# A change to a kernel

A Trainium2 kernel in raw Bass. Each change is traced through the code before it is run; then its result is given, and at the end why.

## The inputs

The reference program's inputs, by name, type and shape:

~~~text
L0_attn_input_seq_embs: float32 [1, 2048, 256]
L0_attn_Wq: float32 [256, 256]
L0_attn_Wk: float32 [256, 256]
L0_attn_Wv: float32 [256, 256]
L0_ffn_w_ln1: float32 [256]
L0_ffn_wq: float32 [256, 256]
L0_ffn_bq: float32 [256]
L0_ffn_wk: float32 [256, 256]
L0_ffn_bk: float32 [256]
L0_ffn_wv: float32 [256, 256]
L0_ffn_bv: float32 [256]
L0_ffn_wo: float32 [256, 256]
L0_ffn_w_ln2: float32 [256]
L0_ffn_w_router: float32 [256, 8]
L0_ffn_w_gate_e: float32 [8, 256, 176]
L0_ffn_w_up_e: float32 [8, 256, 176]
L0_ffn_w_down_e: float32 [8, 176, 256]
L0_ffn_w_sh_gate: float32 [256, 704]
L0_ffn_w_sh_up: float32 [256, 704]
L0_ffn_w_sh_down: float32 [704, 256]
L0_ffn_w_sh_eg: float32 [256, 1]
~~~

## The kernel

This version passes the check below. Parts that the changes do not touch are left out, as marked.

~~~python
from contextlib import ExitStack
import concourse.bass as bass
from concourse import mybir
P = 128
T, D = 2048, 256
H, HD = 16, 16
NT = T // P
CH = 512
NCH = T // CH
KC = D // P
G = 4
NG = H // G
NEXP, MOE_I, SH_I = 8, 176, 704
I_ALL = NEXP * MOE_I + SH_I
NIC = -(-I_ALL // P)
NR = NEXP + 1
LN_EPS, RMS_EPS = 1e-5, 1e-6
THETA = 1000000.0
NEG = -1e30
VC = HD + 1
KROWS = 3 * HD
F32 = mybir.dt.float32
F32R = mybir.dt.float32r
BF16 = mybir.dt.bfloat16
ALU = mybir.AluOpType
ACT = mybir.ActivationFunctionType
AX = mybir.AxisListType
C_ID, C_MMAX, C_MST, C_MA = 0, 128, 256, 384
C_COS = C_MA + H * H
C_SIN = C_COS + NT * 16
C_KEY = C_SIN + NT * 32
C_ALL = C_KEY + NEXP
UNITS = [(g, c) for g in range(NG) for c in (range(NCH) if g < NG - 1 else reversed(range(NCH)))]
NU = len(UNITS)
def score_pieces():
    out = []
    for u, (g, c) in enumerate(UNITS):
        for r in range(CH // P):
            keys = P * (CH // P * c + r + 1)
            for b in range(-(-keys // CH)):
                w = min(CH, keys - b * CH)
                diagonal = (b + 1) * CH >= keys
                for pairs in ([[0, 1]] if 2 * w <= CH else [[0], [1]]):
                    for e in range(2):
                        out.append((u, r, pairs, e, b * CH, w, diagonal))
    return out
PIECES = score_pieces()
STEPS = [(u, kb) for u, (g, c) in enumerate(UNITS) for kb in range(CH // P * (c + 1))]
NS = len(STEPS)
UNIT_FIRST = [STEPS.index((u, 0)) for u in range(NU)]
UNIT_LAST = [s - 1 for s in UNIT_FIRST[1:]] + [NS - 1]
PIECE_END = [max(i for i, p in enumerate(PIECES) if p[0] == u) + 1 for u in range(NU)]
GAPS, LEAD = 3, 4
def first_key_column(s):
    u, kb = STEPS[s]
    return max(0, kb * P - UNITS[u][1] * CH)
def pieces_by_gap():
    cost = [p[5] * len(p[2]) + 100 for p in PIECES]
    share = [0.25, 0.25, 0.5]
    given = [[0] * GAPS for _ in range(NS)]
    i, owed = len(PIECES), 0.0
    for s in reversed(range(NS)):
        for gap in reversed(range(GAPS)):
            given[s][gap] = i
            owed += RATE * share[gap] * 4 * (CH - first_key_column(s))
            while i and (owed > 0):
                if s > UNIT_FIRST[PIECES[i - 1][0]] - LEAD:
                    owed = min(owed, 0.0)
                    break
                i -= 1
                owed -= cost[i]
    return i, given
RATE = 1.1
AHEAD, GIVEN = pieces_by_gap()
MAX_STEP = [-1 if AHEAD >= e else next(s for s in range(NS) if GIVEN[s][-1] >= e) for e in PIECE_END]
def block_program(nc, x, wproj, bqkv, wln, wo, wr, wmoe, consts, sel, out, sq, sa, sx, sn, sc):
    xv = x.rearrange("(t p) d -> p t d", p=P)
    outv = out.rearrange("(t p) d -> p t d", p=P)
    with ExitStack() as ctx:
        def sb(name, shape, dt, stack=ctx):
            return stack.enter_context(nc.sbuf_tensor(name, shape, dt))
        def ps(name, shape, dt=F32, stack=ctx):
            return stack.enter_context(nc.psum_tensor(name, shape, dt))
        def sem(name):
            return ctx.enter_context(nc.semaphore(name))
        res = sb("res", [P, NT, D], F32)
        cst = sb("cst", [P, C_ALL], F32)
        identb = sb("identb", [P, P], BF16)
        mmaxb = sb("mmaxb", [P, P], BF16)
        mstb = sb("mstb", [P, P], BF16)
        lnw = sb("lnw", [P, 2, KC], F32)
        bias = sb("bias", [P, 3 * D], F32)
        zb = sb("zb", [P, CH], BF16)
        ident = cst[:, C_ID:C_ID + P]
        mask_a = cst[:, C_MA:C_MA + H * H].rearrange("p (h g) -> p h g", h=H)
        s2 = ExitStack()
        qs = [sb("qs0", [P, 2, 2, T], F32R, s2)]
        ks = [sb("ks0", [P, 2, T], F32R, s2)]
        v = sb("v", [P, NT, H, VC], F32, s2)
# ... lines 100 to 117 left out
        nmt = sb("nmt", [P, 2, CH // P, 8], F32R, s12)
        nmr = sb("nmr", [8, 2, CH], F32, s12)
        osb = sb("osb", [P, CH], F32, s12)
# ... lines 121 to 179 left out
        lt = sb("lt", [P, 4, NR], F32, s3)
        rt = {n: sb(f"rt_{n}", [P, 4, NEXP], F32, s3) for n in ("d", "e", "p", "is", "key", "oh1", "oh2", "p2", "oh")}
        rs4 = {n: sb(f"rs_{n}", [P, 4], F32, s3) for n in ("mx", "sum", "rec", "m1", "k1", "m2", "k2")}
        sg = sb("sg", [P, 4], F32, s3)
        cw = sb("cw", [P, 4, NR], F32, s3)
        cwr = sb("cwr", [P, 2, 4, NR], F32, s3)
        s3.close()
        p1 = ExitStack()
        tp = ps("tp", [P, CH], F32, p1)
        qt = ps("qt", [P, 4, P], F32, p1)
        pqk = [ps(f"pqk{i}", [P, CH], F32, p1) for i in range(2)]
        pva = [ps(f"pva{i}", [P, CH], F32, p1) for i in range(2)]
        pka = [ps(f"pka{i}", [P, CH], F32, p1) for i in range(2)]
        p1.close()
        p2 = ExitStack()
        mx = [ps(f"mx{i}", [P, CH], F32, p2) for i in range(2)]
        st = [ps(f"st{i}", [P, 2, CH], F32, p2) for i in range(2)]
        o = ps("o", [P, CH], F32, p2)
        misc = ps("misc", [P, CH], F32, p2)
        p2.close()
        p3 = ExitStack()
        pg = [ps(f"pg{i}", [P, CH], F32, p3) for i in range(2)]
        pu = [ps(f"pu{i}", [P, CH], F32, p3) for i in range(2)]
        pc = ps("pc", [P, CH], F32, p3)
        py = [ps(f"py{i}", [P, CH], F32, p3) for i in range(2)]
        side = ps("side", [P, CH], F32, p3)
        p3.close()
        x_in = sem("x_in")
# ... lines 208 to 243 left out
        stk_in = [sem(f"stk_in{i}") for i in range(2)]
        mx_ready = sem("mx_ready")
        mx_read = sem("mx_read")
        nm_step = sem("nm_step")
        nm_ready = sem("nm_ready")
        nt_ready = sem("nt_ready")
        bn = sem("bn")
        nr_ready = sem("nr_ready")
# ... lines 252 to 257 left out
        o_read = sem("o_read")
        ot_ready = sem("ot_ready")
        o_rec = sem("o_rec")
        ctx_ready = sem("ctx_ready")
# ... lines 262 to 312 left out
        def tiles(eng, step):
            for m in range(2):
                step(m, 0)
                step(m, 1)
            with eng.Fori(2, NT // 2 - 1) as m:
                step(m, 0)
                step(m, 1)
            step(NT // 2 - 1, 0)
            step(NT // 2 - 1, 1)
        def at_least(tile, n):
            return not isinstance(tile, int) or tile >= n
        def at_most(tile, n):
            return not isinstance(tile, int) or tile <= n
        misc_uses = {}
        for u in range(NU):
            misc_uses.setdefault(MAX_STEP[u] + 1 if MAX_STEP[u] >= 0 else -1, []).append(("neg", u))
        for u in range(NU):
            misc_uses.setdefault(UNIT_LAST[u] + 1, []).append(("ctx", u))
        misc_order = [use for s in range(-1, NS + 2) for use in misc_uses.get(s, [])]
        MAXIMA, EXPS, SUMS = 4, 5, 6
        A_STEPS = {0: 0, 1: 1, 2: 2, 3: 3, MAXIMA: 5, EXPS: 8, SUMS: 9}
        a_steps = {}
        for t in range(NT):
            base = t * (NS // NT)
            for kind, step in A_STEPS.items():
                a_steps.setdefault(base + step, []).append((kind, t))
        OUTPUT = {1: "y_copy", 2: "out_a", 3: "out_b"}
        PREPARE = {4: "turn_ctx0", 5: "turn_ctx1", 6: "proj_a", 7: "proj_b", 9: "normalise", 10: "turn_h0",
                   11: "turn_h1", 12: "logits", 13: "turn_logits", 14: "softmax", 15: "top2", 16: "turn_comb"}
        PREP_ORDER = [PREPARE[k] for k in sorted(PREPARE)]
        BANKED = ("turn_ctx0", "turn_ctx1", "proj_a", "proj_b", "turn_h0", "turn_h1", "logits", "turn_logits",
                  "turn_comb", "out_a", "out_b")
        def side_plan():
            plan = [(-1, w, 0) for w in PREP_ORDER]
            for c in range(NCH + 1):
                for ic in range(NIC):
                    if c >= 1 and ic in OUTPUT:
                        plan.append((c * NIC + ic, OUTPUT[ic], c - 1))
                    if c + 1 < NCH and ic in PREPARE:
                        plan.append((c * NIC + ic, PREPARE[ic], c + 1))
            return plan
        SIDE = side_plan()
        side_use = {(w, c): n for n, (w, c) in enumerate((w, c) for _, w, c in SIDE if w in BANKED)}
        M3 = NCH * NIC
        MS_AFTER = 3
        def run_side(step, do):
            for at, w, c in SIDE:
                if at == step:
                    do(w, c)
        block = ctx.enter_context(nc.Block())
        @block.sync
        def _(sp):
# ... lines 365 to 372 left out
            def qk_out(m, par):
                sp.wait_ge(q_lo, 2 * m + par + 1)
                for piece, src in ((0, sth), (1, stl)):
                    sp.dma_start(sq[piece].rearrange("(c p) n -> p c n", p=P)[:, :, bass.ds((2 * m + par) * P, P)],
                                 src[:, par, :, :].bitcast(F32)).then_inc(sq_out[par], 16)
            def step(m, par):
                t = 2 * m + par
                if at_least(t, 1):
                    if par:
                        qk_out(m, 0)
                    else:
                        qk_out(m - 1, 1)
                sp.wait_ge(e_a, t + 1)
                sp.dma_start(sa[bass.ds(t, 1), :, :].rearrange("a p n -> p (a n)"), asb[:, par, :]).then_inc(sa_out[par], 16)
# ... lines 387 to 393 left out
            def load_stack(g):
                for dst, base, order in ((qs, 0, (0, 0, 1)), (ks, D, (0, 1, 0))):
                    for b, piece in enumerate(order):
                        src = sq[piece][base + 64 * g:base + 64 * g + 64, :].rearrange("(s e d) n -> e d s n", s=2, e=2)
                        for e in range(2):
                            rows = slice(KROWS * e + HD * b, KROWS * e + HD * b + HD)
                            into = qs[g % 2][rows, :, e, :] if dst is qs else ks[g % 2][rows, :, :]
                            sp.dma_start(into.bitcast(F32), src[e]).then_inc(stk_in[g % 2], 16)
            sp.wait_ge(k_ones[0], 1)
            load_stack(0)
            sp.wait_ge(k_ones[1], 1)
            load_stack(1)
            def load_a(t):
                if t >= 2:
                    sp.wait_ge(a_done, t - 1)
                sp.dma_start(ain[:, t % 2, :], sa[t]).then_inc(a_in[t % 2], 16)
            sp.wait_ge(sx_out, 16)
            sp.wait_ge(v_done, NT)
            sp.wait_ge(mm_ka, NT)
            load_a(0)
            load_a(1)
            next_a = 2
            for s in range(-1, NS + 3):
                for kind, u in misc_uses.get(s - 1, []) if s > -1 else []:
                    g, c = UNITS[u]
                    if kind == "neg":
                        sp.wait_ge(nr_ready, u + 1)
                        sp.dma_start(sn[u], nmr[:, u % 2, :]).then_inc(nr_out[u % 2], 16)
                        sp.wait_ge(nr_out[u % 2], 16 * (u // 2 + 1))
                        for e in range(2):
                            sp.dma_start(qs[g % 2][2 * KROWS:2 * KROWS + 2, :, e, c * CH:(c + 1) * CH].bitcast(F32),
                                         sn[u, 4 * e:4 * e + 4, :].rearrange("(a b) n -> a b n", a=2)).then_inc(nr_in[u % 4], 16)
                for u in range(NU):
                    if s == UNIT_LAST[u] + 3:
                        g, c = UNITS[u]
                        sp.wait_ge(ctx_ready, u + 1)
                        sp.dma_start(sc[:, 4 * c:4 * c + 4, 64 * g:64 * g + 64], ctxs[:, u % 2, :, :]).then_inc(ctx_out[u % 2], 16)
                        if u % NCH == NCH - 1 and g + 2 < NG:
                            sp.wait_ge(av_done, UNIT_LAST[u] + 1)
                            load_stack(g + 2)
                if next_a < NT and s == (next_a - 1) * (NS // NT):
                    load_a(next_a)
                    next_a += 1
            sp.wait_ge(att_end, 4)
            for i in range(2):
                sp.wait_ge(ctx_out[i], 16 * NU // 2)
            for i in range(4):
                sp.wait_ge(nr_in[i], 32 * NU // 4)
            sp.dma_start(woraw[:, :, :], wo.rearrange("(k p) n -> p k n", p=P)).then_inc(ws_in, 16)
            sp.dma_start(wrraw[:, :, :], wr.rearrange("(k p) n -> p k n", p=P)).then_inc(ws_in, 16)
            def load_chunk(c):
                if c >= 1:
                    sp.wait_ge(sd_read, side_use["turn_h1", c - 1] + 1)
                sp.dma_start(ctxin[:, :, :], sc[:, 4 * c:4 * c + 4, :]).then_inc(cx_in, 16)
                sp.dma_start(xin[:, :, :], sx[:, 4 * c:4 * c + 4, :]).then_inc(xr_in, 16)
# ... lines 449 to 464 left out
        def _(pool):
            pool.memset(half[:, :], -0.5).then_inc(half_set, 1)
            pool.memset(v[:, :, :, HD:VC], 1.0).then_inc(v_ones, 1)
            pool.memset(qs[0][:, :, :, :].bitcast(F32), 0.0).then_inc(q_zero[0], 1)
            pool.wait_ge(half_set, 1)
            pool.wait_ge(v_ones, 1)
# ... lines 471 to 473 left out
            for c in range(NCH):
                t4 = slice(4 * c, 4 * c + 4)
                pool.wait_ge(stats, c + 1)
                pool.tensor_scalar(tmpr[:, t4], mv[:, t4, 1], LN_EPS, None, ALU.add).then_inc(rs_step, 1)
                pool.wait_ge(rs_step, 4 * c + 1)
                pool.tensor_tensor(rstd[:, t4], tmpr[:, t4], half[:, :], ALU.pow).then_inc(rs_ln, 4)
# ... lines 480 to 483 left out
                pool.wait_ge(rs_step, 4 * c + 3)
                pool.tensor_scalar(tmpr[:, t4], tmpr[:, t4], RMS_EPS, None, ALU.add).then_inc(rs_step, 1)
                pool.wait_ge(rs_step, 4 * c + 4)
                pool.tensor_tensor(rms1[:, t4], tmpr[:, t4], half[:, :], ALU.pow).then_inc(rs_rms, 4)
# ... lines 488 to 512 left out
            for i in range(2):
                pool.wait_ge(sa_out[i], 16 * (NT // 2))
                pool.wait_ge(sq_out[i], 32 * (NT // 2))
            pool.memset(qs[1][:, :, :, :].bitcast(F32), 0.0).then_inc(q_zero[1], 1)
            pool.wait_ge(q_zero[1], 1)
            pool.memset(ks[1][96:128, :, :].bitcast(F32), 1.0).then_inc(k_ones[1], 1)
            pool.wait_ge(k_ones[1], 1)
            def products(t, m, par):
                pool.wait_ge(a_in[par], 16 * (m + 1))
                if at_least(t, 1):
                    pool.wait_ge(a_log, t)
                for b in range(4):
                    n = 4 * (b + 1)
                    q = ain[:, par, 4 * b * HD:4 * (b + 1) * HD].rearrange("p (h d) -> p h d", d=HD)
                    k = ain[:, par, D:D + n * HD].rearrange("p (g d) -> p g d", d=HD)
                    last = pool.tensor_tensor(qkp[b][:, :, :, :], q.unsqueeze(2).broadcast_to([P, 4, n, HD]),
                                              k.unsqueeze(1).broadcast_to([P, 4, n, HD]), ALU.mult)
                last.then_inc(a_prod, 1)
            TREE_ALL = 4 + 13 + 1
# ... lines 532 to 598 left out
            def mean_squares(c):
                pool.wait_ge(sq_done, c + 1)
                pool.tensor_scalar(msq1[:, :], msq[:, :], 1.0 / D, RMS_EPS, ALU.mult, ALU.add).then_inc(ms_step, 1)
                pool.wait_ge(ms_step, c + 1)
                pool.tensor_tensor(rms2[:, :], msq1[:, :], half3[:, :], ALU.pow).then_inc(r2_ready, 1)
                rt4 = res[:, 4 * c:4 * c + 4, :]
                pool.tensor_tensor(rt4, rt4, x1[:, :, :], ALU.add).then_inc(res_x1, 1)
# ... lines 606 to 614 left out
        def _(act):
            for n in range(3):
                if n < 2:
                    act.wait_ge(w_scaled, n + 1)
                act.activation(wh[:, :, n * CH:(n + 1) * CH], wraw[:, :, n * CH:(n + 1) * CH], ACT.Copy).then_inc(w_hi, 1)
            def hi_of_x(t, par):
                act.wait_ge(tp_ready, t + 1)
                if at_least(t, 2):
                    act.wait_ge(mm_ka, t - 1)
                act.activation(xh[:, par, :, :], tp[:, 0:KC * P].rearrange("p (k n) -> p k n", k=KC), ACT.Copy).then_inc(x_hi, 1)
            def hi_of_q(m, par):
                t = 2 * m + par
                act.wait_ge(qt_ready, t + 1)
                if at_least(m, 1):
                    act.wait_ge(sq_out[par], 32 * m)
                act.activation(sth[:, par, :, :], qt[:, :, :], ACT.Copy).then_inc(q_hi, 1)
            hi_of_x(0, 0)
            act.wait_ge(rs_rms, 4)
            def step(m, par):
# ... lines 634 to 639 left out
                if at_least(t, 2):
                    act.wait_ge(roped, t - 1)
                act.activation(qksb[:, par, :], pqk[par][:, :], ACT.Copy, scale=scale).then_inc(e_qk, 1)
                act.wait_ge(mm_va, t + 1)
                if at_least(t, 2):
# ... lines 645 to 647 left out
                act.activation(asb[:, par, 0:D], pva[par][:, D:2 * D], ACT.Copy)
                act.activation(vst[:, par, :], pva[par][:, 0:D], ACT.Copy, scale=scale).then_inc(e_v, 1)
                act.wait_ge(mm_ka, t + 1)
                act.activation(asb[:, par, D:3 * D], pka[par][:, :], ACT.Copy).then_inc(e_a, 1)
                if at_least(t, 1):
                    if par:
                        hi_of_q(m, 0)
                    else:
                        hi_of_q(m - 1, 1)
            tiles(act, step)
# ... lines 658 to 664 left out
            def exp_pair(s, pr):
                off = first_key_column(s)
                act.wait_ge(st_ready, 2 * s + pr + 1)
                if s >= 2:
                    act.wait_ge(av_done, s - 1)
                act.activation(pt[:, s % 2, pr, :, off:CH], st[pr][:, :, off:CH], ACT.Exp).then_inc(exped, 1)
            def neg_rows(u):
                act.wait_ge(nt_ready, u + 1)
                if u >= 2:
                    act.wait_ge(nr_out[u % 2], 16 * (u // 2))
                act.activation(nmr[:, u % 2, :], misc[0:8, :], ACT.Copy).then_inc(nr_ready, 1)
            for s in range(-1, NS + 3):
                if 0 <= s < NS:
                    exp_pair(s, 0)
                if s - 1 in UNIT_LAST:
                    u = UNIT_LAST.index(s - 1)
                    act.wait_ge(av_done, s)
                    if u >= 1:
                        act.wait_ge(ot_ready, u)
                    act.activation(osb[:, :], o[:, :], ACT.Copy).then_inc(o_read, 1)
                if 0 <= s < NS:
                    exp_pair(s, 1)
                for kind, u in misc_uses.get(s, []):
                    if kind == "neg":
                        neg_rows(u)
                for kind, t in a_steps.get(s, []):
                    if kind == EXPS:
                        act.wait_ge(a_shift, t + 1)
                        if t >= 1:
                            act.wait_ge(a_tree, 18 * (t - 1) + 4)
                        act.activation(aexp[:, :, :], ashift[:, :, :], ACT.Exp).then_inc(a_exp, 1)
            act.wait_ge(o_read, NU)
            act.sem_inc(att_end, 1)
            act.wait_ge(att_end, 4)
            act.wait_ge(ws_in, 32)
            act.activation(woh[:, :, :], woraw[:, :, :], ACT.Copy).then_inc(ws_hi, 1)
            act.activation(wrh[:, :, :], wrraw[:, :, :], ACT.Copy).then_inc(ws_hi, 1)
            def split_weights(ic):
                act.wait_ge(m_in[ic % 2], 16 * (ic // 2 + 1))
                act.activation(mh[ic][:, :, :], mraw[:, ic % 2, :, :], ACT.Copy).then_inc(m_hi, 1)
            def side_act(w, c):
                if w in BANKED:
                    ready = side_use[w, c] + 1
                if w in ("turn_ctx0", "turn_ctx1"):
                    act.wait_ge(sd_ready, ready)
                    act.activation(cth[:, int(w[-1]), :], side[:, :], ACT.Copy).then_inc(sd_hi, 1)
                elif w in ("turn_h0", "turn_h1"):
                    k = int(w[-1])
                    act.wait_ge(sd_ready, ready)
                    act.activation(hth[:, c % 2, k, :], side[:, :], ACT.Copy, scale=lnw[:, 1, k:k + 1]).then_inc(sd_hi, 1)
                elif w == "logits":
                    act.wait_ge(sd_ready, ready)
                    act.activation(lg[:, :], side[0:NR, :], ACT.Copy).then_inc(sd_read, 1)
                elif w == "softmax":
                    act.wait_ge(lt_done, c + 1)
                    act.activation(rt["e"][:, :, :], rt["d"][:, :, :], ACT.Exp)
                    act.activation(sg[:, :], lt[:, :, NEXP], ACT.Tanh, scale=0.5).then_inc(rt_exp, 1)
                elif w == "turn_comb":
                    act.wait_ge(sd_ready, ready)
                    act.activation(combt[0:32, c % 2, :], side[:, :].bitcast(BF16)[0:32, 0:CH], ACT.Copy).then_inc(sd_read, 1)
                elif w == "y_copy":
                    act.wait_ge(y_used, NIC * (c + 1))
                    act.wait_ge(res_x1, min(c + 2, NCH))
                    act.wait_ge(hn_ready, min(c + 2, NCH))
                    for f in range(2):
                        last = act.activation(x1[:, 2 * f:2 * f + 2, :].rearrange("p a n -> p (a n)"), py[f][:, :], ACT.Copy)
# ... lines 731 to 738 left out
            for n in range(M3 + 4):
                if n < M3:
# ... lines 741 to 748 left out
                    if n >= 2:
                        act.wait_ge(y_used, n - 1)
                    act.activation(act_h[:, n % 2, :], act_f[:, n % 2, :], ACT.Copy).then_inc(ah_ready, 1)
                run_side(n, side_act)
        @block.vector
        def _(dve):
# ... lines 755 to 779 left out
            def normalise(t, par):
                dve.wait_ge(rs_ln, t + 1)
                if at_least(t, 2):
                    dve.wait_ge(tp_ready, t - 1)
                for dst in (xnp[:, par, :], xn[:, bass.ds(t, 1), :].rearrange("p a d -> p (a d)")):
                    last = dve.tensor_scalar(dst, res[:, bass.ds(t, 1), :].rearrange("p a d -> p (a d)"),
                                             mv[:, bass.ds(t, 1), 0], rstd[:, bass.ds(t, 1)], ALU.subtract, ALU.mult)
                last.then_inc(xn_done, 1)
            def lo_of_x(t, par):
                dve.wait_ge(x_hi, t + 1)
                if at_least(t, 2):
                    dve.wait_ge(mm_ka, t - 1)
                dve.tensor_tensor(xl[:, par, :, :], tp[:, 0:KC * P].rearrange("p (k n) -> p k n", k=KC),
                                  xh[:, par, :, :].bitcast(F32), ALU.subtract).then_inc(x_lo, 1)
            def lo_of_q(m, par):
                t = 2 * m + par
                dve.wait_ge(q_hi, t + 1)
                dve.tensor_tensor(stl[:, par, :, :], qt[:, :, :], sth[:, par, :, :].bitcast(F32), ALU.subtract).then_inc(q_lo, 1)
# ... lines 798 to 800 left out
            def step(m, par):
# ... lines 802 to 818 left out
                if at_least(t, 1):
                    if par:
                        lo_of_q(m, 0)
                    else:
                        lo_of_q(m - 1, 1)
            tiles(dve, step)
# ... lines 825 to 829 left out
                dve.wait_ge(sa_out[i], 16 * (NT // 2))
                dve.wait_ge(sq_out[i], 32 * (NT // 2))
            dve.memset(alog[:, :, :], 0.0).then_inc(a_sum, 1)
            def take_max(i):
                u, r, pairs, e, k0, w, _ = PIECES[i]
                dve.wait_ge(mx_ready, i + 1)
                if u >= 2:
                    dve.wait_ge(nm_step, 2 * (u - 2) + 1)
                dve.tensor_reduce(mxp[:, u % 2, r, pairs[0]:pairs[-1] + 1, e, k0 // CH],
                                  mx[i % 2][:, 0:w * len(pairs)].rearrange("p (s k) -> p s k", k=w),
                                  AX.X, ALU.max).then_inc(mx_read, 1)
            def negate(u):
                c = UNITS[u][1]
                dve.wait_ge(mx_read, PIECE_END[u])
                if u >= 1:
                    dve.wait_ge(nm_ready, u)
                dve.tensor_reduce(nmx[:, :, :, :], mxp[:, u % 2, :, :, :, 0:c + 1], AX.X, ALU.max, negate=True).then_inc(nm_step, 1)
                dve.wait_ge(nm_step, 2 * u + 1)
                if u >= 2:
                    dve.wait_ge(nt_ready, u - 1)
                dst = nmt[:, u % 2, :, :].rearrange("p r (e a s) -> p r e a s", e=2, a=2)
                src = nmx[:, :, :, :].rearrange("p r s e -> p r e s")
                dve.tensor_copy(dst[:, :, :, 0, :], src).then_inc(nm_step, 1)
                dve.wait_ge(nm_step, 2 * u + 2)
                dve.tensor_tensor(dst[:, :, :, 1, :], src, dst[:, :, :, 0, :].bitcast(F32), ALU.subtract).then_inc(nm_ready, 1)
            def context(u):
                dve.wait_ge(ot_ready, u + 1)
                if u >= 1:
                    dve.wait_ge(ctx_ready, u)
                ov = misc[:, :].rearrange("p (r j d) -> p r j d", r=CH // P, j=G)
                dve.reciprocal(orec[:, :, :], ov[:, :, :, HD]).then_inc(o_rec, 1)
                dve.wait_ge(o_rec, u + 1)
                if u >= 2:
                    dve.wait_ge(ctx_out[u % 2], 16 * (u // 2))
                dve.tensor_tensor(ctxs[:, u % 2, :, :].rearrange("p r (j d) -> p r j d", j=G), ov[:, :, :, 0:HD],
                                  orec[:, :, :].unsqueeze(3).broadcast_to([P, CH // P, G, HD]),
                                  ALU.mult).then_inc(ctx_ready, 1)
            def over_heads(kind, t):
                if kind < 4:
                    if kind == 0:
                        dve.wait_ge(a_prod, t + 1)
                        if t >= 1:
                            dve.wait_ge(a_masked, t)
                        else:
                            dve.wait_ge(a_sum, 1)
                    ins = dve.tensor_reduce(alog[:, 4 * kind:4 * kind + 4, 0:4 * (kind + 1)], qkp[kind][:, :, :, :], AX.X, ALU.add)
                    if kind == 3:
                        ins.then_inc(a_log, 1)
                elif kind == MAXIMA:
                    dve.wait_ge(a_masked, t + 1)
                    dve.tensor_reduce(amx[:, :], amask[:, :, :], AX.X, ALU.max).then_inc(a_max, 1)
                elif kind == SUMS:
                    dve.wait_ge(a_exp, t + 1)
                    if t >= 1:
                        dve.wait_ge(a_rec, t)
                    dve.tensor_reduce(asum[:, :], aexp[:, :, :], AX.X, ALU.add).then_inc(a_sum, 1)
                    dve.wait_ge(a_sum, t + 2)
                    if t >= 1:
                        dve.wait_ge(a_done, t)
                    dve.reciprocal(arec[:, :], asum[:, :]).then_inc(a_rec, 1)
            done = 0
            def take_maxima(upto):
                nonlocal done
                while done < upto:
                    take_max(done)
                    done += 1
                    if done in PIECE_END:
                        negate(PIECE_END.index(done))
            take_maxima(AHEAD)
            for s in range(NS + 4):
                if s < NS:
                    take_maxima(GIVEN[s][1])
                for kind, u in misc_uses.get(s - 1, []):
                    if kind == "ctx":
                        context(u)
                for kind, t in a_steps.get(s, []):
                    if kind != EXPS:
                        over_heads(kind, t)
                if s < NS:
                    take_maxima(GIVEN[s][2])
            dve.wait_ge(ctx_ready, NU)
            dve.sem_inc(att_end, 1)
            dve.wait_ge(att_end, 4)
            dve.memset(combt[:, :, :], 0.0)
            dve.memset(cbt[:, :, :], 0.0).then_inc(c3_set, 1)
            steps = [0]
            def small(ins):
                ins.then_inc(rt_step, 1)
                steps[0] += 1
                dve.wait_ge(rt_step, steps[0])
            def side_dve(w, c):
                if w in BANKED:
                    use = side_use[w, c]
                if w in ("turn_ctx0", "turn_ctx1"):
                    k = int(w[-1])
                    dve.wait_ge(sd_hi, 4 * c + k + 1)
                    dve.tensor_tensor(ctl[:, k, :], side[:, :], cth[:, k, :].bitcast(F32), ALU.subtract).then_inc(sd_read, 1)
                elif w in ("proj_a", "proj_b"):
                    r = slice(0, 2) if w == "proj_a" else slice(2, 4)
                    dve.wait_ge(sd_ready, use + 1)
                    dve.wait_ge(xr_in, 16 * (c + 1))
                    if c >= 1:
# ... lines 932 to 936 left out
                    if w == "proj_b":
                        dve.wait_ge(sd_read, use + 1)
                        if c >= 1:
                            dve.wait_ge(r2_ready, c)
# ... lines 941 to 957 left out
                elif w == "turn_logits":
                    dve.wait_ge(sd_ready, use + 1)
                    if c >= 1:
                        dve.wait_ge(cb_ready, c)
                    dve.tensor_copy(lt[:, :, :], side[:, 0:64].rearrange("p (r n) -> p r n", r=4)[:, :, 0:NR]).then_inc(sd_read, 1)
                    dve.wait_ge(sd_read, use + 1)
                    small(dve.tensor_reduce(rs4["mx"][:, :], lt[:, :, 0:NEXP], AX.X, ALU.max))
                    dve.tensor_tensor(rt["d"][:, :, :], lt[:, :, 0:NEXP], rs4["mx"][:, :].unsqueeze(2).broadcast_to([P, 4, NEXP]),
# ... lines 966 to 980 left out
                            small(dve.scalar_tensor_tensor(out=rt["p2"][:, :, :], in0=rt["oh1"][:, :, :], scalar=-4.0,
                                                           in1=rt["p"][:, :, :], op0=ALU.mult, op1=ALU.add))
# ... lines 983 to 993 left out
                elif w in ("out_a", "out_b"):
                    t2 = slice(4 * c + 2 * (w == "out_b"), 4 * c + 2 * (w == "out_b") + 2)
                    dve.wait_ge(sd_ready, use + 1)
                    dve.wait_ge(res_x1, c + 1)
                    dve.tensor_tensor(res[:, t2, :], res[:, t2, :], side[:, :].rearrange("p (r n) -> p r n", r=2),
                                      ALU.add).then_inc(sd_read, 1)
                    dve.wait_ge(sd_read, use + 1)
                    dve.sem_inc(out_ready, 1)
            run_side(-1, side_dve)
# ... lines 1003 to 1021 left out
        def _(pe):
            def three(dst, a_hi, a_lo, b_hi, b_lo, k):
                pe.matmul(dst, a_hi, b_hi, start=(k == 0), stop=False)
                pe.matmul(dst, a_hi, b_lo, start=False, stop=False)
                return pe.matmul(dst, a_lo, b_hi, start=False, stop=(k == KC - 1))
            def turn_x(t, par):
                pe.wait_ge(xn_done, t + 1)
                if at_least(t, 1):
                    pe.wait_ge(x_lo, t)
                for k in range(KC):
                    last = pe.transpose(tp[:, k * P:(k + 1) * P], xnp[:, par, k * P:(k + 1) * P], ident)
                last.then_inc(tp_ready, 1)
            def turn_q(t, par):
                pe.wait_ge(roped, t + 1)
                if at_least(t, 1):
                    pe.wait_ge(q_lo, t)
                for f in range(4):
                    last = pe.transpose(qt[:, f, :], qkr[:, par, f * P:(f + 1) * P], ident)
                last.then_inc(qt_ready, 1)
            pe.wait_ge(c_in, 16)
            turn_x(0, 0)
            def step(m, par):
# ... lines 1044 to 1047 left out
                if at_least(t, 2):
                    pe.wait_ge(e_a, t - 1)
                for n, (dst, done) in enumerate(((pqk, mm_qk), (pva, mm_va), (pka, mm_ka))):
                    if isinstance(t, int) and t == 0:
                        pe.wait_ge(w_lo, n + 1)
                    w = slice(n * CH, (n + 1) * CH)
                    for k in range(KC):
                        last = three(dst[par][:, :], xh[:, par, k, :], xl[:, par, k, :], wh[:, k, w], wl[:, k, w], k)
                    last.then_inc(done, 1)
                if at_least(t, 1):
                    turn_q(t - 1, 1 - par)
            tiles(pe, step)
            turn_q(NT - 1, 1)
            pe.wait_ge(q_lo, NT)
            pe.wait_ge(e_a, NT)
            pe.wait_ge(cst_bf, 1)
            pe.wait_ge(v_ones, 1)
            pe.wait_ge(v_done, NT)
            def max_piece(i):
                u, r, pairs, e, k0, w, diagonal = PIECES[i]
                g, c = UNITS[u]
                if i >= 2:
                    pe.wait_ge(mx_read, i - 1)
                q0 = c * CH + r * P
                for n, pair in enumerate(pairs):
                    last = pe.matmul(mx[i % 2][:, n * w:(n + 1) * w], qs[g % 2][0:2 * KROWS, pair, e, q0:q0 + P],
                                     ks[g % 2][0:2 * KROWS, pair, k0:k0 + w], start=True, stop=not diagonal)
                    if diagonal:
                        last = pe.matmul(mx[i % 2][:, (n + 1) * w - P:(n + 1) * w], identb[:, :], mmaxb[:, :],
                                         start=False, stop=True)
                last.then_inc(mx_ready, 1)
            def scores(s, pr):
                u, kb = STEPS[s]
                g, c = UNITS[u]
                off = first_key_column(s)
                if s >= 1:
                    pe.wait_ge(exped, 2 * s + pr - 1)
                for e in range(2):
                    diagonal = kb * P >= c * CH
                    last = pe.matmul(st[pr][:, e, off:CH], ks[g % 2][:, pr, kb * P:(kb + 1) * P],
                                     qs[g % 2][:, pr, e, c * CH + off:(c + 1) * CH], start=True, stop=not diagonal)
                    if diagonal:
                        last = pe.matmul(st[pr][:, e, off:off + P], identb[:, :], mstb[:, :], start=False, stop=True)
                last.then_inc(st_ready, 1)
            def weigh(s):
                u, kb = STEPS[s]
                g, c = UNITS[u]
                off = first_key_column(s)
                pe.wait_ge(exped, 2 * s + 2)
                if kb == 0 and u >= 1:
                    pe.wait_ge(o_read, u)
                for j in range(G):
                    last = pe.matmul(o[32 * j:32 * j + VC, off:CH], v[:, kb, 4 * g + j, :],
                                     pt[:, s % 2, j // 2, j % 2, off:CH], start=(kb == 0), stop=(kb == 4 * c + 3))
                last.then_inc(av_done, 1)
            def misc_use(kind, u, before):
                if before:
                    pe.wait_ge(nr_ready if before[0] == "neg" else ctx_ready, before[1] + 1)
                if kind == "neg":
                    pe.wait_ge(nm_ready, u + 1)
                    for r in range(CH // P):
                        last = pe.transpose(misc[0:8, r * P:(r + 1) * P], nmt[:, u % 2, r, :].bitcast(F32), ident)
                    last.then_inc(nt_ready, 1)
                else:
                    pe.wait_ge(o_read, u + 1)
                    for r in range(CH // P):
                        last = pe.transpose(misc[:, r * P:(r + 1) * P], osb[:, r * P:(r + 1) * P], ident)
                    last.then_inc(ot_ready, 1)
            def before_scores(s):
                u, kb = STEPS[s]
                if kb == 0:
                    pe.wait_ge(nr_in[u % 4], 32 * (u // 4 + 1))
            def give(upto):
                while given[0] < upto:
                    i = given[0]
                    g = UNITS[PIECES[i][0]][0]
                    if i == 0 or UNITS[PIECES[i - 1][0]][0] != g:
                        pe.wait_ge(stk_in[g % 2], 16 * 12 * (g // 2 + 1))
                    max_piece(i)
                    given[0] += 1
            given = [0]
            before = None
            pe.matmul(o[:, :], zb[:, 0:P], zb[:, :], start=True, stop=True).then_inc(o_zero, 1)
            for use in misc_uses.get(-1, []):
                give(min(PIECE_END[use[1]] + 2, AHEAD))
                misc_use(*use, before)
                before = use
            give(AHEAD)
            before_scores(0)
            scores(0, 0)
            scores(0, 1)
            for s in range(NS + 2):
                if s < NS - 1:
                    before_scores(s + 1)
                    scores(s + 1, 0)
                if s < NS:
                    give(GIVEN[s][0])
                if s < NS - 1:
                    scores(s + 1, 1)
                if s < NS:
                    give(GIVEN[s][1])
                if s < NS:
                    weigh(s)
                    give(GIVEN[s][2])
                for use in misc_uses.get(s, []):
                    misc_use(*use, before)
                    before = use
            pe.wait_ge(ctx_ready, NU)
            pe.sem_inc(att_end, 1)
            pe.wait_ge(att_end, 4)
            def side_pe(w, c):
                if w not in BANKED:
                    return
                use = side_use[w, c]
                if use:
                    pe.wait_ge(sd_read, use)
                if w in ("turn_ctx0", "turn_ctx1", "turn_h0", "turn_h1"):
                    k = int(w[-1])
                    if w.startswith("turn_ctx"):
                        pe.wait_ge(cx_in, 16 * (c + 1))
                    else:
                        pe.wait_ge(hn_ready, c + 1)
                    for r in range(4):
                        last = pe.transpose(side[:, r * P:(r + 1) * P], ctxin[:, r, k * P:(k + 1) * P], ident)
                elif w in ("proj_a", "proj_b"):
                    pe.wait_ge(ws_lo, 2)
                    for r in range(2):
# ... lines 1175 to 1195 left out
            def down(n):
                c, ic = divmod(n, NIC)
                pe.wait_ge(al_ready, n + 1)
                if ic == 0 and c >= 1:
                    pe.wait_ge(y_read, c)
                for f in range(2):
                    for i, (a, b) in enumerate(((mh, act_h), (mh, act_l), (ml, act_h))):
                        last = pe.matmul(py[f][:, :], a[ic][:, 4 + f, :], b[:, n % 2, :],
                                         start=(ic == 0 and i == 0), stop=(ic == NIC - 1 and i == 2))
                last.then_inc(y_used, 1)
# ... lines 1206 to 1208 left out
            for n in range(M3 + 4):
# ... lines 1210 to 1212 left out
                if n < M3:
# ... lines 1214 to 1217 left out
                    for dst, at, done in ((pg, 0, g_ready), (pu, 2, u_ready)):
                        for k in range(KC):
                            last = three(dst[n % 2][:, :], mh[ic][:, at + k, :], ml[ic][:, at + k, :],
                                         hth[:, c % 2, k, :], htl[:, c % 2, k, :], k)
                        last.then_inc(done, 1)
                    if ic == 0:
                        pe.wait_ge(sd_read, side_use["turn_comb", c] + 1)
# ... lines 1225 to 1228 left out
def kernel(**inputs):
# ... lines 1230 to 1263 left out
    sel = np.tile((owner[None, :] == np.arange(NR)[:, None]).astype(np.float32), (3, 1))
# ... lines 1265 to 1267 left out
    io = {n: nc.dram_tensor(n, v.shape, mybir.dt.from_np(v.dtype), kind="ExternalInput").ap() for n, v in arrays.items()}
    io["out"] = nc.dram_tensor("out", (T, D), F32, kind="ExternalOutput").ap()
    for name, shape in (("sq", (2, 2 * D, T)), ("sa", (NT, P, 3 * D)), ("sx", (P, NT, D)), ("sn", (NU, 8, CH)), ("sc", (P, NT, D))):
        io[name] = nc.dram_tensor(name, shape, F32, kind="Internal").ap()
# ... lines 1272 to 1275 left out
~~~

## The check

Each version is built for the chip and then run in the instruction-level simulator with its race detector on. The run must end, and the outputs must be finite and agree with the reference within bounds. A version can fail by a data race, a semaphore race, a deadlock, NaN or inf, wrong values, a read of memory that it has not written, or a refusal by the build. The simulator fills memory that was never written with NaN and refuses most reads of bytes that still belong to an earlier tile. The race detector takes semaphore waits and drains, with what follows from them, as order. Queue order serves between TensorE's matmuls and transposes, except in the row-tile case below; on another engine it does not order a compute instruction's write after an earlier compute instruction's read, whatever the distance. It also counts as data races, when nothing orders them, two engines on one PSUM bank and 32-partition quadrant, reads included; two matmuls from different row tiles of one tiling mode into one bank and quadrant; and two Pool instructions in which different Q7 cores both read or both write the same 16 partitions, the cores being counted from each operand's start partition. A wait on an engine's compute instruction covers its earlier compute instructions. Most reads of SBUF or PSUM bytes last written under another tensor's name are refused, padding included.

## Change 1, to the kernel above

~~~diff
--- before.py
+++ after.py
@@ -73,6 +73,29 @@
 RATE = 1.1
 AHEAD, GIVEN = pieces_by_gap()
 MAX_STEP = [-1 if AHEAD >= e else next(s for s in range(NS) if GIVEN[s][-1] >= e) for e in PIECE_END]
+TURNS = {}
+for u in range(NU):
+    TURNS.setdefault(MAX_STEP[u] + 1 if MAX_STEP[u] >= 0 else -1, []).append(("neg", u))
+for u in range(NU):
+    TURNS.setdefault(UNIT_LAST[u] + 1, []).append(("ctx", u))
+def bank_plan():
+    plan, done = {}, 0
+    def give(place, upto):
+        nonlocal done
+        plan.setdefault(place, []).extend(("piece", i) for i in range(done, upto))
+        done = max(done, upto)
+    for turn in TURNS.get(-1, []):
+        give((-1, 0), min(PIECE_END[turn[1]] + 2, AHEAD))
+        plan[-1, 0].append(turn)
+    give((-1, 0), AHEAD)
+    for s in range(NS + 2):
+        for gap in range(GAPS):
+            give((s, gap), GIVEN[s][gap] if s < NS else done)
+        plan[s, GAPS - 1] += TURNS.get(s, [])
+    return plan
+BANK_PLAN = bank_plan()
+BANK_USES = [use for place in BANK_PLAN for use in BANK_PLAN[place]]
+BANK_AT = {use: n for n, use in enumerate(BANK_USES)}
 def block_program(nc, x, wproj, bqkv, wln, wo, wr, wmoe, consts, sel, out, sq, sa, sx, sn, sc):
     xv = x.rearrange("(t p) d -> p t d", p=P)
     outv = out.rearrange("(t p) d -> p t d", p=P)
@@ -192,10 +215,9 @@
         pka = [ps(f"pka{i}", [P, CH], F32, p1) for i in range(2)]
         p1.close()
         p2 = ExitStack()
-        mx = [ps(f"mx{i}", [P, CH], F32, p2) for i in range(2)]
+        mx = [ps(f"mx{i}", [P, CH], F32, p2) for i in range(3)]
         st = [ps(f"st{i}", [P, 2, CH], F32, p2) for i in range(2)]
         o = ps("o", [P, CH], F32, p2)
-        misc = ps("misc", [P, CH], F32, p2)
         p2.close()
         p3 = ExitStack()
         pg = [ps(f"pg{i}", [P, CH], F32, p3) for i in range(2)]
@@ -323,12 +345,6 @@
             return not isinstance(tile, int) or tile >= n
         def at_most(tile, n):
             return not isinstance(tile, int) or tile <= n
-        misc_uses = {}
-        for u in range(NU):
-            misc_uses.setdefault(MAX_STEP[u] + 1 if MAX_STEP[u] >= 0 else -1, []).append(("neg", u))
-        for u in range(NU):
-            misc_uses.setdefault(UNIT_LAST[u] + 1, []).append(("ctx", u))
-        misc_order = [use for s in range(-1, NS + 2) for use in misc_uses.get(s, [])]
         MAXIMA, EXPS, SUMS = 4, 5, 6
         A_STEPS = {0: 0, 1: 1, 2: 2, 3: 3, MAXIMA: 5, EXPS: 8, SUMS: 9}
         a_steps = {}
@@ -414,7 +430,7 @@
             load_a(1)
             next_a = 2
             for s in range(-1, NS + 3):
-                for kind, u in misc_uses.get(s - 1, []) if s > -1 else []:
+                for kind, u in TURNS.get(s - 1, []) if s > -1 else []:
                     g, c = UNITS[u]
                     if kind == "neg":
                         sp.wait_ge(nr_ready, u + 1)
@@ -672,7 +688,7 @@
                 act.wait_ge(nt_ready, u + 1)
                 if u >= 2:
                     act.wait_ge(nr_out[u % 2], 16 * (u // 2))
-                act.activation(nmr[:, u % 2, :], misc[0:8, :], ACT.Copy).then_inc(nr_ready, 1)
+                act.activation(nmr[:, u % 2, :], mx[BANK_AT["neg", u] % 3][0:8, :], ACT.Copy).then_inc(nr_ready, 1)
             for s in range(-1, NS + 3):
                 if 0 <= s < NS:
                     exp_pair(s, 0)
@@ -684,7 +700,7 @@
                     act.activation(osb[:, :], o[:, :], ACT.Copy).then_inc(o_read, 1)
                 if 0 <= s < NS:
                     exp_pair(s, 1)
-                for kind, u in misc_uses.get(s, []):
+                for kind, u in TURNS.get(s, []):
                     if kind == "neg":
                         neg_rows(u)
                 for kind, t in a_steps.get(s, []):
@@ -836,7 +852,7 @@
                 if u >= 2:
                     dve.wait_ge(nm_step, 2 * (u - 2) + 1)
                 dve.tensor_reduce(mxp[:, u % 2, r, pairs[0]:pairs[-1] + 1, e, k0 // CH],
-                                  mx[i % 2][:, 0:w * len(pairs)].rearrange("p (s k) -> p s k", k=w),
+                                  mx[BANK_AT["piece", i] % 3][:, 0:w * len(pairs)].rearrange("p (s k) -> p s k", k=w),
                                   AX.X, ALU.max).then_inc(mx_read, 1)
             def negate(u):
                 c = UNITS[u][1]
@@ -856,7 +872,7 @@
                 dve.wait_ge(ot_ready, u + 1)
                 if u >= 1:
                     dve.wait_ge(ctx_ready, u)
-                ov = misc[:, :].rearrange("p (r j d) -> p r j d", r=CH // P, j=G)
+                ov = mx[BANK_AT["ctx", u] % 3][:, :].rearrange("p (r j d) -> p r j d", r=CH // P, j=G)
                 dve.reciprocal(orec[:, :, :], ov[:, :, :, HD]).then_inc(o_rec, 1)
                 dve.wait_ge(o_rec, u + 1)
                 if u >= 2:
@@ -899,7 +915,7 @@
             for s in range(NS + 4):
                 if s < NS:
                     take_maxima(GIVEN[s][1])
-                for kind, u in misc_uses.get(s - 1, []):
+                for kind, u in TURNS.get(s - 1, []):
                     if kind == "ctx":
                         context(u)
                 for kind, t in a_steps.get(s, []):
@@ -1063,19 +1079,40 @@
             pe.wait_ge(cst_bf, 1)
             pe.wait_ge(v_ones, 1)
             pe.wait_ge(v_done, NT)
-            def max_piece(i):
+            def max_piece(i, bank):
                 u, r, pairs, e, k0, w, diagonal = PIECES[i]
                 g, c = UNITS[u]
-                if i >= 2:
-                    pe.wait_ge(mx_read, i - 1)
+                if i == 0 or UNITS[PIECES[i - 1][0]][0] != g:
+                    pe.wait_ge(stk_in[g % 2], 16 * 12 * (g // 2 + 1))
                 q0 = c * CH + r * P
                 for n, pair in enumerate(pairs):
-                    last = pe.matmul(mx[i % 2][:, n * w:(n + 1) * w], qs[g % 2][0:2 * KROWS, pair, e, q0:q0 + P],
+                    last = pe.matmul(bank[:, n * w:(n + 1) * w], qs[g % 2][0:2 * KROWS, pair, e, q0:q0 + P],
                                      ks[g % 2][0:2 * KROWS, pair, k0:k0 + w], start=True, stop=not diagonal)
                     if diagonal:
-                        last = pe.matmul(mx[i % 2][:, (n + 1) * w - P:(n + 1) * w], identb[:, :], mmaxb[:, :],
+                        last = pe.matmul(bank[:, (n + 1) * w - P:(n + 1) * w], identb[:, :], mmaxb[:, :],
                                          start=False, stop=True)
                 last.then_inc(mx_ready, 1)
+            def bank_use(kind, n):
+                at = BANK_AT[kind, n]
+                bank = mx[at % 3]
+                if at >= 3:
+                    k, i = BANK_USES[at - 3]
+                    pe.wait_ge({"piece": mx_read, "neg": nr_ready, "ctx": ctx_ready}[k], i + 1)
+                if kind == "piece":
+                    max_piece(n, bank)
+                elif kind == "neg":
+                    pe.wait_ge(nm_ready, n + 1)
+                    for r in range(CH // P):
+                        last = pe.transpose(bank[0:8, r * P:(r + 1) * P], nmt[:, n % 2, r, :].bitcast(F32), ident)
+                    last.then_inc(nt_ready, 1)
+                else:
+                    pe.wait_ge(o_read, n + 1)
+                    for r in range(CH // P):
+                        last = pe.transpose(bank[:, r * P:(r + 1) * P], osb[:, r * P:(r + 1) * P], ident)
+                    last.then_inc(ot_ready, 1)
+            def bank_uses(s, gap):
+                for use in BANK_PLAN[s, gap]:
+                    bank_use(*use)
             def scores(s, pr):
                 u, kb = STEPS[s]
                 g, c = UNITS[u]
@@ -1100,39 +1137,12 @@
                     last = pe.matmul(o[32 * j:32 * j + VC, off:CH], v[:, kb, 4 * g + j, :],
                                      pt[:, s % 2, j // 2, j % 2, off:CH], start=(kb == 0), stop=(kb == 4 * c + 3))
                 last.then_inc(av_done, 1)
-            def misc_use(kind, u, before):
-                if before:
-                    pe.wait_ge(nr_ready if before[0] == "neg" else ctx_ready, before[1] + 1)
-                if kind == "neg":
-                    pe.wait_ge(nm_ready, u + 1)
-                    for r in range(CH // P):
-                        last = pe.transpose(misc[0:8, r * P:(r + 1) * P], nmt[:, u % 2, r, :].bitcast(F32), ident)
-                    last.then_inc(nt_ready, 1)
-                else:
-                    pe.wait_ge(o_read, u + 1)
-                    for r in range(CH // P):
-                        last = pe.transpose(misc[:, r * P:(r + 1) * P], osb[:, r * P:(r + 1) * P], ident)
-                    last.then_inc(ot_ready, 1)
             def before_scores(s):
                 u, kb = STEPS[s]
                 if kb == 0:
                     pe.wait_ge(nr_in[u % 4], 32 * (u // 4 + 1))
-            def give(upto):
-                while given[0] < upto:
-                    i = given[0]
-                    g = UNITS[PIECES[i][0]][0]
-                    if i == 0 or UNITS[PIECES[i - 1][0]][0] != g:
-                        pe.wait_ge(stk_in[g % 2], 16 * 12 * (g // 2 + 1))
-                    max_piece(i)
-                    given[0] += 1
-            given = [0]
-            before = None
             pe.matmul(o[:, :], zb[:, 0:P], zb[:, :], start=True, stop=True).then_inc(o_zero, 1)
-            for use in misc_uses.get(-1, []):
-                give(min(PIECE_END[use[1]] + 2, AHEAD))
-                misc_use(*use, before)
-                before = use
-            give(AHEAD)
+            bank_uses(-1, 0)
             before_scores(0)
             scores(0, 0)
             scores(0, 1)
@@ -1140,18 +1150,13 @@
                 if s < NS - 1:
                     before_scores(s + 1)
                     scores(s + 1, 0)
-                if s < NS:
-                    give(GIVEN[s][0])
+                bank_uses(s, 0)
                 if s < NS - 1:
                     scores(s + 1, 1)
-                if s < NS:
-                    give(GIVEN[s][1])
+                bank_uses(s, 1)
                 if s < NS:
                     weigh(s)
-                    give(GIVEN[s][2])
-                for use in misc_uses.get(s, []):
-                    misc_use(*use, before)
-                    before = use
+                bank_uses(s, 2)
             pe.wait_ge(ctx_ready, NU)
             pe.sem_inc(att_end, 1)
             pe.wait_ge(att_end, 4)
~~~

### Trace

1. Hunks in order.
 - Module level: `TURNS` replaces `misc_uses`. `bank_plan()` lists pieces and turns per (step, gap). `BANK_AT` numbers each use.
 - PSUM: `mx` grows from 2 to 3 tensors and `misc` goes.
 - Inside the program, `misc_uses` and the unused `misc_order` go.
 - SP: loop reads `TURNS`.
 - ACT: `neg_rows` reads `mx[BANK_AT["neg", u] % 3][0:8, :]`; loop reads `TURNS`.
 - DVE: `take_max` reads `mx[BANK_AT["piece", i] % 3]`; `context` reads the bank of `("ctx", u)`; loop reads `TURNS`.
 - PE: `max_piece` takes a bank and the `stk_in` wait. `bank_use` waits on the use three back. `misc_use` and `give` go, and the main loop calls `bank_uses(s, gap)`.

2. Space and names. PSUM holds 8 banks: `mx` 3, `st` 2x2, `o` 1, total 8. A piece writes columns 0 to w*len(pairs) and DVE reads the same range; neg writes rows 0:8 over 512 columns and ACT reads those; ctx writes the whole bank. Each reader takes the same `BANK_AT` index as its writer, under the same tensor name. ACT and DVE may read PSUM. Closed.

3. Is a bank rewritten before it is read? `pe.wait_ge({"piece": mx_read, "neg": nr_ready, "ctx": ctx_ready}[k], i + 1)` names the last reader of the use at-3, each counter rising once per index in order. `ctx_ready` follows `o_rec`, so it covers both reads of the context bank. Earlier holders of the bank were waited for by their successors. The 3 banks differ, so no other engine touches the bank being written. `start=True` clears bits of that bank only, as the Trainium skill's PSUM page describes, and no other group is open there. No race follows.

4. Does the new wait meet the consumers' order? DVE at step s runs `take_maxima(GIVEN[s][1])`, then `context(u)` for `TURNS.get(s - 1)`, then `take_maxima(GIVEN[s][2])`. On PE, ctx u is last in its list at s-1 = `UNIT_LAST[u] + 1`, since negs are appended first. After it come the pieces of gaps (s, 0) and (s, 1). The third use after ctx waits `ctx_ready >= u+1`. Two pieces in those gaps are harmless, but with three, DVE would need the third piece's `mx_ready` before reaching `context(u)`. The counts must be computed.

5. Costs. Unit c has 12+16c pieces. Backwards, r=3 gives 4+4c pieces of 612; r=2 gives 4 of 484 then 4c of 612; r=1 gives 2+4c of 612; r=0 gives 2 of 356 then 4c of 612. Totals for c=0..3: 6320, 16112, 25904, 35696. A full step supplies 2252.8 (gap 2: 1126.4, gaps 1 and 0: 563.2 each); the last three steps of a unit supply 1689.6, 1126.4, 563.2. Unit starts: 0, 4, 12, 24, 40, 44, 52, 64, 80, 84, 92, 104, 120, 136, 148, 156.

6. Late transitions, s = unit start + 1. Unit 15 may be given only at s <= 152 and is placed by step 150; owed then resets until 144. Unit 14 ends by 138, unit 13 in gap 2 of 121 at the latest (25907.2 against 25904), with resets until 132 and 116. So s=157, 149, 137 and 121 have no pieces in gaps 0 and 1.

7. From step 116 on, supply A runs with no further reset, because each unit is reached below its LEAD limit. At s=105, A is 25907.2, 26470.4, 27033.6 after gaps 2, 1, 0, and the placed cost goes 26416, 27028, 27640: two pieces. At s=93, 85, 81, 65, 53, 45, 41 and 25 the same sum also gives two. For example, at 65 A is 102502.4, 103065.6, 103628.8 and placed cost is 102676, 103160, 103644.

8. Transition s=13, ctx of unit 1 (`UNIT_LAST[1]` = 11, so ctx is at step 12).
 - Supply from 116 down to 13: 13 full steps 29286.4, units 10, 9, 8 add 23654.4, 14643.2, 5632, group 1 adds 76595.2, unit 3 adds 32665.6, unit 2 without step 12 adds 21401.6. The sum is 203878.4 after gap 0; 203315.2 after gap 1; 202752 after gap 2.
 - Cost of units 12 down to 4: 35696 + 35696 + 25904 + 16112 + 6320 + 84032 = 203760. Unit 4 (c=0) ends backwards with 203048, then 203404, then 203760.
 - Gap 2 leaves 203048 placed. Gap 1 owes 267.2 and places one 356 piece: 203404. Gap 0 owes 474.4, places 356, still owes 118.4, and places unit 3's last piece of 612, allowed as 13 <= 20.
 - Units 0 to 3 hold 144 pieces. Forward, gap (13, 0) holds pieces 143 and 144, gap (13, 1) holds piece 145, and `GIVEN[13][1]` is 146. Three pieces.

9. Running it. Let ctx 1 be use n. Pieces 143, 144, 145 are n+1, n+2, n+3. For piece 145, `BANK_USES[at - 3]` is ("ctx", 1), so PE stops at `ctx_ready >= 2`. DVE at s=13 enters `take_maxima(146)`: it takes 143, runs `negate(3)` (needing `nt_ready >= 2`, already reachable), takes 144, then waits `mx_ready >= 146` for piece 145. `context(1)`, the only source of `ctx_ready` = 2, comes later on the same DVE queue, and the vector queue is strict FIFO by the Trainium skill's PSUM page. Neither side can move. The old `misc` bank did not tie pieces to `ctx_ready`, so this cycle is new.

10. Is anything met earlier? At s=5 A is 217395.2, 217958.4, 218521.6 after gaps 2, 1, 0, while placed cost is 217936, 218548, 218548: one piece, no stall. At startup, neg turns follow their unit's pieces by up to two, and ACT's `neg_rows` in iteration -1 needs only `nt_ready` and SP's `nr_out`; DVE's `negate` waits on earlier transposes. PE advances there. The omitted lines do not bear on this order.

11. Weighing: banks, names and overwrite waits hold up. The cycle between PE on `ctx_ready` and DVE on `mx_ready` at step 13 is fixed by static program order, so it should occur on every schedule. The forecast is a deadlock during attention, before any output is written.

Verdict before the run: it deadlocks (chance of passing: 4 in 100).

### Result

The version deadlocked.

~~~text
DeadlockException: Deadlock detected!
simulate(): machine quiescent with 41 timeline(s) still parked — deadlock:
  core 0 I-1332: parked on SemWait { wait: SyncWait { sync_type: semaphore, id: 147, ant_name: Some("nt_ready"), wait_mode: sem_ge_imm, wait_value: Some(4), wait_reg: None }, receive_overhead_ns: 4 }
  core 0 I-206: parked on SemWait { wait: SyncWait { sync_type: semaphore, id: 163, ant_name: Some("ctx_ready"), wait_mode: sem_ge_imm, wait_value: Some(2), wait_reg: None }, receive_overhead_ns: 0 }
  core 0 I-3561: parked on SemWait { wait: SyncWait { sync_type: semaphore, id: 143, ant_name: Some("mx_ready"), wait_mode: sem_ge_imm, wait_value: Some(146), wait_reg: None }, receive_overhead_ns: 11 }
  core 0 I-662: parked on SemWait { wait: SyncWait { sync_type: semaphore, id: 169, ant_name: Some("a_log"), wait_mode: sem_ge_imm, wait_value: Some(2), wait_reg: None }, receive_overhead_ns: 35 }
  core 0 I-7230: parked on SemWait { wait: SyncWait { sync_type: semaphore, id: 163, ant_name: Some("ctx_ready"), wait_mode: sem_ge_imm, wait_value: Some(2), wait_reg: None }, receive_overhead_ns: 29 }
[cut]
~~~

## Trying a fix

Steps 4, 8 and 9 found this cycle: `I-3561` is DVE waiting for `mx_ready` 146, piece 145, inside `take_maxima(GIVEN[13][1])`; one printed `ctx_ready` 2 wait is PE's before that piece, and `nt_ready` 4 is ACT's `neg_rows(3)` behind it. DVE must take its bank uses in PE's order, so `context` goes first.

~~~diff
--- before.py
+++ after.py
@@ -914,9 +914,9 @@
             take_maxima(AHEAD)
             for s in range(NS + 4):
-                if s < NS:
-                    take_maxima(GIVEN[s][1])
                 for kind, u in TURNS.get(s - 1, []):
                     if kind == "ctx":
                         context(u)
+                if s < NS:
+                    take_maxima(GIVEN[s][1])
                 for kind, t in a_steps.get(s, []):
                     if kind != EXPS:
~~~

`context(u)` now follows `take_maxima(GIVEN[s - 1][2])` and precedes the pieces of gap (s, 0), exactly where PE places the turn. Its `ot_ready` needs only `o_read` from ACT's iteration s - 1 and earlier pieces, so no new cycle shows. Bank waits and counts stay. The risk left is a race or another wait in omitted lines, since the first run stopped at step 13; that weighs little. Chance of passing: 88 in 100.

The patched version passed the check.

The pass confirms that serving `context(u)` first cures the cycle; the patched version was not run on a chip. "must" in the cause is too strong: `context(1)` need only precede piece 145. "needs only" in the forecast omits PE's wait for the reader of the use three back. At each context turn, DVE now serves the maxima of gaps 0 and 1 after `context(u)`. The three-bank rotation stays whole.

## Why change 1 failed

The rule is that a reader may not wait, directly or through another engine, for a use a full rotation or more after one that it has yet to read. It rests on where the code places its waits and on the Trainium skill's PSUM page: VectorE's queue is strict FIFO. Before, pieces waited for their bank on `mx_read` alone and the context had `misc`, so the same DVE order was safe. A chip would hang too (not run).

The trace in hindsight. The forecast was right. Steps 8 and 9 decided it, and they hold: three pieces follow ctx 1 in gaps 0 and 1 of s=13. Recounting gives 203048, 203404 and 203760 placed, with 203878.4 supplied after gap 0. The other transitions of step 7 recount to two pieces each, and s=5 to one. The first run got past startup to step 13, as step 10 expected. The patched version ran to the end and passed, so no second fault was hidden behind the cycle in this check.

To carry over. When uses of separate PSUM banks are merged into one rotation, compare the producer's order of uses with the order in which each reading engine serves them. Check whether any reader waits, directly or through another engine, for a use that lies a full rotation or more after one it has not yet read.
